# Expert output accumulation overlapped across two tiles with a per-tile wait table, destination rows computed on the Vector engine, and routing-phase loads reordered

A Trainium2 kernel in raw Bass, reviewed for correctness before it was run.

## The reference

~~~python
import numpy as np
import jax
import jax.numpy as jnp
def _softmax(x, axis=-1):
    return jax.nn.softmax(x, axis=axis)
def _gelu(x):
    return jax.nn.gelu(x, approximate=True)
def _silu(x):
    return jax.nn.silu(x)
def _sigmoid(x):
    return jax.nn.sigmoid(x)
def _layernorm(x, axis=-1, eps=1e-05):
    m = jnp.mean(x, axis=axis, keepdims=True)
    v = jnp.var(x, axis=axis, keepdims=True)
    return (x - m) / jnp.sqrt(v + eps)
def _scatter_add(tgt, idx, src, axis=0):
    return tgt.at[idx].add(src)
def _segment_sum(src, seg, n):
    return jax.ops.segment_sum(src, seg, n)
kernel_name = 'mk_seq_preln_d1_jaxref_r8_403096'
def setup_inputs(seed: int=0):
    np.random.seed(seed)
    _w = jnp.asarray
    def _L0_attn_setup():
        import jax, jax.numpy as jnp
        import numpy as np
        import math
        B, S, E, H = (2, 256, 128, 8)
        Dh = E // H
        def _pos_encoding(s, e):
            pos = jnp.arange(s, dtype=jnp.float32)[:, None]
            div = jnp.exp(jnp.arange(0, e, 2, dtype=jnp.float32) * (-math.log(10000.0) / e))
            pe = jnp.zeros((s, e), jnp.float32)
            pe = pe.at[:, 0::2].set(jnp.sin(pos * div))
            pe = pe.at[:, 1::2].set(jnp.cos(pos * div))
            return pe
        def _rel_shift(ps):
            b, h, s1, s2 = ps.shape
            padded = jnp.pad(ps, ((0, 0), (0, 0), (0, 0), (1, 0)))
            return padded.reshape(b, h, s2 + 1, s1)[:, :, 1:, :].reshape(b, h, s1, s2)
        def _forward(inputs, ln_gamma, ln_beta, Wq, bq, Wk, bk, Wv, bv, Wp, u_bias, v_bias, Wo, bo):
            b, s, e = inputs.shape
            mu = inputs.mean(-1, keepdims=True)
            var = inputs.var(-1, keepdims=True)
            xn = (inputs - mu) / jnp.sqrt(var + 1e-05) * ln_gamma + ln_beta
            xh = xn.reshape(b, s, H, Dh)
            q = xh @ Wq + bq
            k = xh @ Wk + bk
            v = xh @ Wv + bv
            pe = _pos_encoding(s, e).reshape(s, H, Dh)
            p = pe @ Wp
            content = jnp.einsum('bqhd,bkhd->bhqk', q + u_bias, k)
            pos_score = jnp.einsum('bqhd,khd->bhqk', q + v_bias, p)
            pos_score = _rel_shift(pos_score)
            score = (content + pos_score) / jnp.sqrt(jnp.float32(e))
            attn = jax.nn.softmax(score, axis=-1)
            ctx = jnp.einsum('bhqk,bkhd->bqhd', attn, v).reshape(b, s, e)
            return ctx @ Wo + bo
        key = jax.random.key(seed)
        ks = jax.random.split(key, 9)
        g = lambda k, shp: jax.random.normal(k, shp, jnp.float32) * 0.02
        return {'inputs': jax.random.normal(ks[0], (B, S, E), jnp.float32), 'ln_gamma': jnp.ones((E,), jnp.float32), 'ln_beta': jnp.zeros((E,), jnp.float32), 'Wq': g(ks[1], (Dh, Dh)), 'bq': jnp.zeros((Dh,), jnp.float32), 'Wk': g(ks[2], (Dh, Dh)), 'bk': jnp.zeros((Dh,), jnp.float32), 'Wv': g(ks[3], (Dh, Dh)), 'bv': jnp.zeros((Dh,), jnp.float32), 'Wp': g(ks[4], (Dh, Dh)), 'u_bias': g(ks[5], (H, Dh)), 'v_bias': g(ks[6], (H, Dh)), 'Wo': g(ks[7], (E, E)), 'bo': jnp.zeros((E,), jnp.float32)}
    _L0_attn_in = _L0_attn_setup()
    def _L0_ffn_setup():
        import jax, jax.numpy as jnp
        import numpy as np
        SQRT_2_PI = 0.7978845608028654
        GELU_COEF = 0.044715
        LN_EPS = 1e-06
        TOP_K = 2
        def gelu_kernel(x):
            inner = SQRT_2_PI * (x + GELU_COEF * x ** 3)
            return 0.5 * x * (1.0 + jnp.tanh(inner))
        key = jax.random.key(seed)
        ks = jax.random.split(key, 8)
        B, S, D, F, E = (2, 256, 128, 512, 8)
        s = lambda d: 1.0 / np.sqrt(d)
        return {'x': jax.random.normal(ks[0], (B, S, D), jnp.float32), 'Wr1': jax.random.normal(ks[1], (D, D // 2), jnp.float32) * s(D), 'br1': jnp.zeros((D // 2,), jnp.float32), 'ln_scale': jnp.ones((D // 2,), jnp.float32), 'ln_bias': jnp.zeros((D // 2,), jnp.float32), 'Wr2': jax.random.normal(ks[2], (D // 2, E), jnp.float32) * s(D // 2), 'br2': jnp.zeros((E,), jnp.float32), 'W1': jax.random.normal(ks[3], (E, D, 2 * F), jnp.float32) * s(D), 'b1': jnp.zeros((E, 2 * F), jnp.float32), 'W2': jax.random.normal(ks[4], (E, F, D), jnp.float32) * s(F), 'b2': jnp.zeros((E, D), jnp.float32)}
    _L0_ffn_in = _L0_ffn_setup()
    _d = {'L0_attn_inputs': _L0_attn_in['inputs'], 'L0_attn_ln_gamma': _L0_attn_in['ln_gamma'], 'L0_attn_ln_beta': _L0_attn_in['ln_beta'], 'L0_attn_Wq': _L0_attn_in['Wq'], 'L0_attn_bq': _L0_attn_in['bq'], 'L0_attn_Wk': _L0_attn_in['Wk'], 'L0_attn_bk': _L0_attn_in['bk'], 'L0_attn_Wv': _L0_attn_in['Wv'], 'L0_attn_bv': _L0_attn_in['bv'], 'L0_attn_Wp': _L0_attn_in['Wp'], 'L0_attn_u_bias': _L0_attn_in['u_bias'], 'L0_attn_v_bias': _L0_attn_in['v_bias'], 'L0_attn_Wo': _L0_attn_in['Wo'], 'L0_attn_bo': _L0_attn_in['bo'], 'L0_ffn_Wr1': _L0_ffn_in['Wr1'], 'L0_ffn_br1': _L0_ffn_in['br1'], 'L0_ffn_ln_scale': _L0_ffn_in['ln_scale'], 'L0_ffn_ln_bias': _L0_ffn_in['ln_bias'], 'L0_ffn_Wr2': _L0_ffn_in['Wr2'], 'L0_ffn_br2': _L0_ffn_in['br2'], 'L0_ffn_W1': _L0_ffn_in['W1'], 'L0_ffn_b1': _L0_ffn_in['b1'], 'L0_ffn_W2': _L0_ffn_in['W2'], 'L0_ffn_b2': _L0_ffn_in['b2']}
    _x0 = _d['L0_attn_inputs']
    _d['L0_attn_inputs'] = jax.random.normal(jax.random.fold_in(jax.random.key(seed), 1), (8, 1024, 128), dtype=_x0.dtype)
    del _x0
    return _d
def reference(L0_attn_inputs, L0_attn_ln_gamma, L0_attn_ln_beta, L0_attn_Wq, L0_attn_bq, L0_attn_Wk, L0_attn_bk, L0_attn_Wv, L0_attn_bv, L0_attn_Wp, L0_attn_u_bias, L0_attn_v_bias, L0_attn_Wo, L0_attn_bo, L0_ffn_Wr1, L0_ffn_br1, L0_ffn_ln_scale, L0_ffn_ln_bias, L0_ffn_Wr2, L0_ffn_br2, L0_ffn_W1, L0_ffn_b1, L0_ffn_W2, L0_ffn_b2):
    def _L0_attn_ref(inputs, ln_gamma, ln_beta, Wq, bq, Wk, bk, Wv, bv, Wp, u_bias, v_bias, Wo, bo):
        import jax, jax.numpy as jnp
        import numpy as np
        import math
        B, S, E, H = (2, 256, 128, 8)
        Dh = E // H
        def _pos_encoding(s, e):
            pos = jnp.arange(s, dtype=jnp.float32)[:, None]
            div = jnp.exp(jnp.arange(0, e, 2, dtype=jnp.float32) * (-math.log(10000.0) / e))
            pe = jnp.zeros((s, e), jnp.float32)
            pe = pe.at[:, 0::2].set(jnp.sin(pos * div))
            pe = pe.at[:, 1::2].set(jnp.cos(pos * div))
            return pe
        def _rel_shift(ps):
            b, h, s1, s2 = ps.shape
            padded = jnp.pad(ps, ((0, 0), (0, 0), (0, 0), (1, 0)))
            return padded.reshape(b, h, s2 + 1, s1)[:, :, 1:, :].reshape(b, h, s1, s2)
        def _forward(inputs, ln_gamma, ln_beta, Wq, bq, Wk, bk, Wv, bv, Wp, u_bias, v_bias, Wo, bo):
            b, s, e = inputs.shape
            mu = inputs.mean(-1, keepdims=True)
            var = inputs.var(-1, keepdims=True)
            xn = (inputs - mu) / jnp.sqrt(var + 1e-05) * ln_gamma + ln_beta
            xh = xn.reshape(b, s, H, Dh)
            q = xh @ Wq + bq
            k = xh @ Wk + bk
            v = xh @ Wv + bv
            pe = _pos_encoding(s, e).reshape(s, H, Dh)
            p = pe @ Wp
            content = jnp.einsum('bqhd,bkhd->bhqk', q + u_bias, k)
            pos_score = jnp.einsum('bqhd,khd->bhqk', q + v_bias, p)
            pos_score = _rel_shift(pos_score)
            score = (content + pos_score) / jnp.sqrt(jnp.float32(e))
            attn = jax.nn.softmax(score, axis=-1)
            ctx = jnp.einsum('bhqk,bkhd->bqhd', attn, v).reshape(b, s, e)
            return ctx @ Wo + bo
        return _forward(inputs, ln_gamma, ln_beta, Wq, bq, Wk, bk, Wv, bv, Wp, u_bias, v_bias, Wo, bo)
    def _L0_ffn_ref(x, Wr1, br1, ln_scale, ln_bias, Wr2, br2, W1, b1, W2, b2):
        import jax, jax.numpy as jnp
        import numpy as np
        SQRT_2_PI = 0.7978845608028654
        GELU_COEF = 0.044715
        LN_EPS = 1e-06
        TOP_K = 2
        def gelu_kernel(x):
            inner = SQRT_2_PI * (x + GELU_COEF * x ** 3)
            return 0.5 * x * (1.0 + jnp.tanh(inner))
        E = W1.shape[0]
        h = jnp.einsum('bsd,dk->bsk', x, Wr1) + br1
        mu = jnp.mean(h, axis=-1, keepdims=True)
        var = jnp.mean((h - mu) ** 2, axis=-1, keepdims=True)
        h = (h - mu) * jax.lax.rsqrt(var + LN_EPS) * ln_scale + ln_bias
        h = gelu_kernel(h)
        router_logits = jnp.einsum('bsk,ke->bse', h, Wr2) + br2
        routing_probs = jax.nn.softmax(router_logits, axis=-1)
        top_k_probs, top_k_indices = jax.lax.top_k(routing_probs, TOP_K)
        top_k_probs = top_k_probs / jnp.sum(top_k_probs, axis=-1, keepdims=True)
        expert_mask = jnp.sum(jax.nn.one_hot(top_k_indices, E, dtype=x.dtype) * top_k_probs[..., None], axis=-2)
        output = jnp.zeros_like(x)
        for e in range(E):
            x12 = jnp.einsum('bsd,df->bsf', x, W1[e]) + b1[e]
            x1, x2 = jnp.split(x12, 2, axis=-1)
            g = x1 * gelu_kernel(x2)
            y = jnp.einsum('bsf,fd->bsd', g, W2[e]) + b2[e]
            output = output + y * expert_mask[:, :, e][:, :, None]
        return output
    x = L0_attn_inputs
    x = x + _L0_attn_ref(_layernorm(x, axis=-1), L0_attn_ln_gamma, L0_attn_ln_beta, L0_attn_Wq, L0_attn_bq, L0_attn_Wk, L0_attn_bk, L0_attn_Wv, L0_attn_bv, L0_attn_Wp, L0_attn_u_bias, L0_attn_v_bias, L0_attn_Wo, L0_attn_bo)
    x = x + _L0_ffn_ref(_layernorm(x, axis=-1), L0_ffn_Wr1, L0_ffn_br1, L0_ffn_ln_scale, L0_ffn_ln_bias, L0_ffn_Wr2, L0_ffn_br2, L0_ffn_W1, L0_ffn_b1, L0_ffn_W2, L0_ffn_b2)
    return x
_drawn_inputs = setup_inputs
def setup_inputs(seed=0):
    import zlib
    import numpy as np
    out = dict(_drawn_inputs(seed))
    spreads = {'L0_attn_ln_gamma': (1.0, 0.6),
     'L0_attn_ln_beta': (0.0, 0.585),
     'L0_attn_bq': (0.0, 0.8),
     'L0_attn_bk': (0.0, 2.0),
     'L0_attn_bv': (0.0, 0.1),
     'L0_attn_bo': (0.0, 0.1),
     'L0_ffn_br1': (0.0, 0.1),
     'L0_ffn_ln_scale': (1.0, 0.2),
     'L0_ffn_ln_bias': (0.0, 0.1),
     'L0_ffn_br2': (0.0, 0.1),
     'L0_ffn_b1': (0.0, 0.1),
     'L0_ffn_b2': (0.0, 0.1)}
    factors = {'L0_attn_Wq': 8.0,
     'L0_attn_Wk': 8.0,
     'L0_attn_Wv': 5.541,
     'L0_attn_Wp': 46.883,
     'L0_attn_u_bias': 26.954,
     'L0_attn_v_bias': 173.546}
    for name, (base, spread) in spreads.items():
        noise = np.random.default_rng([zlib.crc32(name.encode()), seed]).standard_normal(out[name].shape)
        drawn = base * np.exp(spread * noise) if base else spread * noise
        out[name] = jnp.asarray(drawn.astype(out[name].dtype))
    for name, factor in factors.items():
        out[name] = (out[name] * factor).astype(out[name].dtype)
    return out
~~~

## The kernel before

This version passed the check below.

Parts that the change does not touch are left out, as marked.

~~~python
from contextlib import ExitStack
import concourse.bass as bass
from concourse import mybir
F32, F32R, BF16 = mybir.dt.float32, mybir.dt.float32r, mybir.dt.bfloat16
I32, U32 = mybir.dt.int32, mybir.dt.uint32
ALU = mybir.AluOpType
ACT = mybir.ActivationFunctionType
AX = mybir.AxisListType
B, S, E, H = 8, 1024, 128, 8
D = E // H
P = 128
NB = S // P
SCALE = float(E) ** -0.5
LN_EPS = 1e-5
FAR = -1.0e30
HALF = 512
HPB = S // HALF
S1U = NB * HPB + HPB
S2U = NB + 1
S1_BUFS = 3
RING = 4
LATE = 2
SLOTS = 4
AHEAD = 2
FEAT = 2 * D
KROWS = 3 * FEAT
MROW = KROWS
STK = 6 * 16
STRIPS = 4
VW = 32
RH = 64
NX = 8
TOPK = 2
F = 512
ROUTER_EPS = 1e-6
TOKENS = B * S
HALVES = 2
ROWS = HALVES * P
REGION = TOKENS + ROWS
ROW = E + 4
TILES = TOPK * TOKENS // ROWS + NX
TABLE = TILES + 4
TURNS = 4
CHUNKS = F // P
UNROLL = 4
def known(eng, value):
    return value if isinstance(value, int) else eng.to_reg(value)
def batches(nc, eng):
    return nc.Fori(0, B, engines=[eng.engine], hint_back_edge=True)
def attention_phase(nc, dram):
    ctx = ExitStack()
    with ctx:
        def sb(name, shape, dt=F32):
            return ctx.enter_context(nc.sbuf_tensor(name, shape, dt))
        def pb(name, shape):
            return ctx.enter_context(nc.psum_tensor(name, shape, F32))
        def sem(name):
            return ctx.enter_context(nc.semaphore(name))
# ... lines 59 to 79 left out
        QL, QU, K = (sb(n, [P, SLOTS, S], F32R) for n in ("QL", "QU", "K"))
# ... lines 81 to 115 left out
        LN_N, LOW_N, POS_N, NORM_N, HI_N, RS_N = 3 * NB, 8, 8, 5, 8, 7
        E_AT = [1, 2, 4, 6, 7, 8, 9, 10]
        E_N, PIECES = E_AT[-1], len(E_AT)
        M_ORDER = {(h, u): name for h in range(H) for u, name in ((1, "row"), (3, "context"))}
        M_ORDER.update({(1, 5): "project 1", (1, 7): "shifted 1", (6, 6): "values 0"})
        W_ORDER = {(1, 0): "turn 0", (1, 2): "turn 1", (1, 4): "project 0", (1, 6): "shifted 0", (6, 5): "super", (6, 7): "values 1"}
        SPREAD = {"super": ((6, 0), (6, 2), (6, 4), (6, 5))}
        PARTS = {**{place: (name, 0, 1) for order in (M_ORDER, W_ORDER) for place, name in order.items() if name not in SPREAD},
                 **{place: (name, i, len(places)) for name, places in SPREAD.items() for i, place in enumerate(places)}}
        HIGH_AT = ((2, 5), (2, 6), (3, 0), (3, 1), (4, 1), (4, 2))
        LOW_AT = ((2, 6), (2, 7), (3, 1), (3, 2), (4, 2), (4, 3), (4, 4), (4, 6))
        UPPER_AT = ((4, 3), (4, 5))
        POSITIONS_AT = ((2, 7), (2, 8), (3, 1), (3, 3), (3, 5), (3, 7), (5, 2), (5, 4))
        NORMALIZE_AT = (1, 4, 5, 6, 7)
        COPIES = ("values 0", "values 1", "turn 0", "turn 1", "shifted 0", "shifted 1")
        M_PLACES = sorted(M_ORDER)
        M_PRO, M_N = 5, len(M_PLACES)
        M_IDX = {place: n for n, place in enumerate(M_PLACES)}
        M_OF = {M_ORDER[place]: n for place, n in M_IDX.items()}
        W_OF = {W_ORDER[place]: n for n, place in enumerate(sorted(W_ORDER))}
        W_PRO, W_N = 1, len(W_ORDER)
        PLACES = {"c": ((0, 0), (1, 0)), "k": ((2, 0),), "gl": ((0, 1),), "gu": ((1, 1),)}
        ST_N = 16 * 2 * sum(len(p) for p in PLACES.values())
        STORE_AT = {(3, 0): ("c", 0), (3, 2): ("c", 1), (3, 4): ("k", 0), (4, 4): ("gl", 0), (4, 7): ("gu", 0)}
        READY = {"c": 2, "k": 4, "gl": 6, "gu": 8}
        PAIRS_AT = {1: (-1, 6), 4: (0, 0), 6: (0, 2), 8: (0, 4)}
        def stored_to(nb, op, low, row):
            return dram["operands"][bass.ds(nb % 2, 1), op, :, 2 * low + row, :, :].rearrange("o h d s -> (o h) d s")
        DVE_SET, DVE_BIAS, POOL_SET = 13, 11, 15
        D_W, D_CST = 16 * 8, 16 * 5
# ... lines 146 to 149 left out
        def _(sp):
            sp.dma_start(xt[:, :, :], dram["x"][0].rearrange("(t p) e -> p t e", p=P)).then_inc(d_x, 16)
            for t, n in ((w_q, "wq"), (w_k, "wk"), (w_v, "wv"), (w_p, "wp"), (w_o, "wo")):
                sp.dma_start(t[:, :], dram[n]).then_inc(d_w, 16)
            sp.dma_start(cols[:, :], dram["cols"]).then_inc(d_w, 16)
            sp.dma_start(vu[:, :], dram["vu"]).then_inc(d_w, 16)
            sp.dma_start(bo_rows[:, :], dram["bo"].partition_broadcast(P)).then_inc(d_w, 16)
            for i, t in enumerate(rot):
                sp.dma_start(t[:, :], dram["rot"][i]).then_inc(d_cst, 16)
# ... lines 159 to 639 left out
        def _(v):
# ... lines 641 to 736 left out
            v.memset(K[MROW:MROW + 1, :, :].bitcast(F32), 1.0).then_inc(set_dve, 1)
            v.wait_ge(d_w, D_W)
            v.tensor_tensor(bias_qv[:, :], cols[:, 2:3], vu[:, 0:1], ALU.add).then_inc(set_dve, 1)
            v.tensor_tensor(bias_qu[:, :], cols[:, 2:3], vu[:, 1:2], ALU.add).then_inc(set_dve, 1)
            v.memset(bv_wide[:, :], 1.0).then_inc(set_dve, 1)
            v.wait_ge(set_dve, 10)
            v.tensor_scalar(bv_wide[:, :], bv_wide[:, :], cols[:, 4:5], None, ALU.mult).then_inc(set_dve, 1)
            for t in range(NB):
                normalize(0, t)
            v.wait_ge(d_cst, D_CST)
            v.tensor_copy(parts["pe"][0][:, :], g_lo[:, 0:S]).then_inc(set_dve, 1)
            v.wait_ge(set_dve, 12)
            v.tensor_tensor(parts["pe"][1][:, :], g_lo[:, 0:S], parts["pe"][0][:, :].bitcast(F32), ALU.subtract).then_inc(set_dve, 1)
            v.wait_ge(set_dve, DVE_SET)
            v.wait_ge(set_pool, POOL_SET)
# ... lines 752 to 817 left out
def att_layout(i):
# ... lines 819 to 826 left out
    return {"x": a["inputs"][:B], "wq": diag(a["Wq"]), "wk": diag(a["Wk"]), "wv": diag(a["Wv"]), "wp": diag(a["Wp"].T),
            "wo": a["Wo"], "cols": np.stack([a["ln_gamma"], a["ln_beta"], np.tile(a["bq"], H), np.tile(a["bk"], H), np.tile(a["bv"], H)], 1),
            "vu": np.stack([a["v_bias"].reshape(-1), a["u_bias"].reshape(-1)], 1),  "bo": a["bo"],
            "rot": rot, "to_upper": to_upper, "pe": pe, "hsum": hsum}
def expert_tensors(nc, ctx):
    def sb(name, shape, dt=F32):
        return ctx.enter_context(nc.sbuf_tensor(name, shape, dt))
    return {"w1": sb("w1_all", [P, NX * 2 * F]), "w2": sb("w2_all", [P, NX * (F // P) * E]),
            "b1": sb("b1_all", [P, NX * 2 * CHUNKS]), "b2": sb("b2_all", [P, NX * E]),
            "ident": sb("ident_f", [P, P]),
            "tile_expert": sb("tile_expert", [P, TABLE]),
            "expert_no": sb("expert_no", [1, TABLE], I32), "row_no": sb("row_no", [1, TABLE], I32)}
def routing_phase(nc, dram, keep):
    ctx = ExitStack()
    with ctx:
        def sb(name, shape, dt=F32):
            return ctx.enter_context(nc.sbuf_tensor(name, shape, dt))
        def sem(name):
            return ctx.enter_context(nc.semaphore(name))
        wr1, wr2 = sb("wr1", [P, RH]), sb("wr2", [RH, NX])
        br1, lns, lnb, br2 = sb("br1", [P, RH]), sb("lns", [P, RH]), sb("lnb", [P, RH]), sb("br2", [P, NX])
# ... lines 848 to 859 left out
        oh, both = sb("oh", [P, NB, TOPK, NX]), sb("both", [P, NB, NX], BF16)
        pos, prod, posf = sb("pos", [P, NB, NX]), sb("prod", [P, NB, TOPK, NX]), sb("posf", [P, NB, TOPK])
        carry = sb("carry", [P, NX])
        start = sb("start", [P, NX])
        cnt, ti32, tiles = sb("cnt", [P, NX]), sb("ti32", [P, NX], I32), sb("tiles", [P, NX])
        cum, tno = sb("cum", [P, NX]), sb("tno", [P, TABLE])
        past, used = sb("past", [P, TABLE, NX - 1], BF16), sb("used", [P, TABLE, NX - 1], BF16)
        first, cap = sb("first", [P, TABLE]), sb("cap", [P, TABLE])
        padrow, padi = sb("padrow", [P, HALVES, ROW]), sb("padi", [1, NX], I32)
        ex, gd = sb("ex", [P, NB]), sb("gd", [P, NB])
        def pb(name, shape):
            return ctx.enter_context(nc.psum_tensor(name, shape, F32))
        pT, pH, pG = pb("pT", [P, S]), pb("pH", [P, NB * RH]), pb("pG", [RH, S])
        pL, pR = pb("pL", [P, NB * NX]), pb("pR", [P, NB * NX + NX])
        d_w, d_big = sem("router_in"), sem("experts_in")
        d_x = [sem(f"x_in_r{i}") for i in range(UNROLL)]
        setp, setd = sem("set_pool_r"), sem("set_dve_r")
        a_dve, a_rs, a_tr, a_ev = sem("a_dve"), sem("a_rs"), sem("a_tr"), sem("a_ev")
        b_h, b_dve, b_rs, b_gelu, b_gt, b_gev, b_lg = (sem(n) for n in ("b_h", "b_dve", "b_rs", "b_gelu", "b_gt", "b_gev", "b_lg"))
        c_dve, c_rank, rows_free = sem("c_dve"), sem("c_rank"), sem("rows_free")
        scat = [sem(f"scattered{i}") for i in range(2)]
        t_dve, t_exp, t_pad = sem("t_dve"), sem("t_exp"), sem("t_pad")
        block = ctx.enter_context(nc.Block())
        A_N, A_STATS = 2 * NB + NB + 1, 2 * NB
        B_STATS, B_N = 1 + 2 * NB, 1 + 2 * NB + NB + 2
        C_N, C_BOTH, C_DLT = 1 + 2 * NB + 5 + 5 + 4, 1 + 2 * NB + 5, 2 + 2 * NB
        SCAT_N = 16 * NB * TOPK
        D_W, SETP, SETD = 16 * 6, 9, 3
        D_BIG = 16 * (2 * NX + 2)
        @block.sync
        def _(sp):
            for t, n in ((wr1, "wr1"), (wr2, "wr2")):
                sp.dma_start(t[:, :], dram[n]).then_inc(d_w, 16)
            for t, n in ((br1, "br1"), (lns, "lns"), (lnb, "lnb"), (br2, "br2")):
                sp.dma_start(t[:, :], dram[n].partition_broadcast(P)).then_inc(d_w, 16)
            def load(nb, k):
                sp.dma_start(xb[k][:, :, :], dram["x2s"][bass.ds(nb % B + 1, 1)].rearrange("o (t p) e -> p (o t) e", p=P)).then_inc(d_x[k], 16)
            for k in range(UNROLL):
                load(k, k)
            for e in range(NX):
                sp.dma_start(keep["w1"][:, 2 * F * e:2 * F * (e + 1)], dram["w1"][e]).then_inc(d_big, 16)
                sp.dma_start(keep["w2"][:, F * e:F * (e + 1)].rearrange("p (c d) -> p c d", d=E),
                             dram["w2"][e].rearrange("(c p) d -> p c d", p=P)).then_inc(d_big, 16)
            sp.dma_start(keep["b1"][:, :], dram["b1"]).then_inc(d_big, 16)
            sp.dma_start(keep["b2"][:, :], dram["b2"].partition_broadcast(P)).then_inc(d_big, 16)
            with sp.Fori(0, B // UNROLL) as it:
                for k in range(UNROLL):
                    nb = it * UNROLL + k
                    sp.wait_ge(d_w, D_W)
                    sp.wait_ge(a_dve, known(sp, nb * A_N + A_N))
                    load(nb + UNROLL, k)
            for k in range(UNROLL):
                sp.wait_ge(d_x[k], (B // UNROLL + 1) * 16)
            sp.wait_ge(d_big, D_BIG)
            sp.wait_ge(t_dve, 1)
            for e in range(NX):
                row = nc.values_load(padi[0:1, e:e + 1], engines=(mybir.EngineType.SP,), min_val=0, max_val=NX * REGION - ROWS,
                                     skip_runtime_bounds_check_because="a region has room for every token and a tile")
                sp.dma_start(dram["xs"][bass.ds(row, ROWS), :].rearrange("(a p) r -> p a r", p=P), padrow[:, :, :]).then_inc(t_pad, 16)
            sp.wait_ge(t_pad, 16 * NX)
        @block.gpsimd
        def _(po):
            po.memset(ident[:, :], 0.0).then_inc(setp, 1)
            po.memset(tri[:, :], 1.0).then_inc(setp, 1)
            po.memset(mhalf[:, :], -0.5).then_inc(setp, 1)
            po.iota(iota8[:, :], pattern=[[1, NX]], base=0, channel_multiplier=0, allow_small_or_imprecise_dtypes=True).then_inc(setp, 1)
            po.iota(rows[UNROLL - 1][:, :, E], pattern=[[P, NB]], base=0, channel_multiplier=1, allow_small_or_imprecise_dtypes=True).then_inc(setp, 1)
            po.iota(carry[:, :], pattern=[[REGION, NX]], base=0, channel_multiplier=0, allow_small_or_imprecise_dtypes=True).then_inc(setp, 1)
            po.iota(tno[:, :], pattern=[[1, TABLE]], base=0, channel_multiplier=0, allow_small_or_imprecise_dtypes=True).then_inc(setp, 1)
            po.wait_ge(setp, 7)
            po.affine_select(out=ident[:, :], in_=ident[:, :], compare_op=ALU.not_equal, fill=1.0, base=0,
                             pattern=[[-1, P]], channel_multiplier=1).then_inc(setp, 1)
            po.affine_select(out=tri[:, :], in_=tri[:, :], compare_op=ALU.is_gt, fill=0.0, base=0,
                             pattern=[[1, P]], channel_multiplier=-1).then_inc(setp, 1)
            def rstd(done, out, var, eps, stats, stats_n, nb):
                have, mine = known(po, stats_n), known(po, nb * 2 + 1)
                po.wait_ge(setp, SETP)
                po.wait_ge(stats, have)
                po.tensor_scalar(out[:, :], var[:, :, 1], eps, None, ALU.add).then_inc(done, 1)
                po.wait_ge(done, mine)
                po.tensor_tensor(out[:, :], out[:, :], mhalf[:, :], ALU.pow).then_inc(done, 1)
# ... lines 941 to 949 left out
            with po.Fori(0, B // UNROLL) as it:
                for k in range(UNROLL):
                    nb = it * UNROLL + k
                    rstd_b(nb + 1)
                    placed = known(po, nb * C_N + C_N)
                    po.wait_ge(setp, SETP)
                    po.wait_ge(c_dve, placed)
                    for t in range(NB):
# ... lines 958 to 962 left out
                        for j in range(TOPK):
                            po.indirect_dma_start(dram["xs"], bass.IndirectOffsetOnAxis(idx[k][:, t, j:j + 1], 0),
                                                  rows[k][:, t, :], None).then_inc(scat[k % 2], 16)
                for k in range(2):
                    po.wait_ge(scat[k], (it + 1) * (2 * SCAT_N))
                po.sem_inc(rows_free, 1)
        @block.tensor
        def _(pe):
            pe.wait_ge(d_w, D_W)
            pe.wait_ge(setp, SETP)
            pe.wait_ge(setd, SETD)
            def turn(nb, k):
                pe.wait_ge(a_dve, nb * A_N + A_N)
                if not (isinstance(nb, int) and nb == 0):
                    pe.wait_ge(a_ev, nb * 2)
# ... lines 978 to 987 left out
            def logits(nb):
                active, read = known(pe, nb + 1), known(pe, nb * 2)
                pe.wait_ge(setd, SETD)
                pe.wait_ge(b_gelu, active)
                if not (isinstance(nb, int) and nb == 0):
# ... lines 993 to 997 left out
                if not (isinstance(nb, int) and nb == 0):
                    pe.wait_ge(c_dve, (nb - 1) * C_N + 1)
                for t in range(NB):
                    mm = pe.matmul(pL[:, NX * t:NX * t + NX], gT[:, P * t:P * t + P], wr2[:, :], start=True, stop=True)
                mm.then_inc(b_lg, 1)
            def ranks(nb):
                pe.wait_ge(c_dve, nb * C_N + C_BOTH)
                pe.matmul(pR[:, 0:NB * NX], tri[:, :], both[:, :, :].rearrange("p t e -> p (t e)"), start=True, stop=False, skip_group_check=True)
                for t in range(NB - 1):
# ... lines 1007 to 1026 left out
        def _(act):
            act.wait_ge(setp, SETP)
            def turned(nb):
                act.wait_ge(a_tr, nb + 1)
                if not (isinstance(nb, int) and nb == 0):
                    act.wait_ge(b_h, nb)
                for i in range(2):
                    act.activation(hT[:, 512 * i:512 * i + 512], pT[:, 512 * i:512 * i + 512], ACT.Copy).then_inc(a_ev, 1)
            def gelu(nb):
                act.wait_ge(b_dve, nb * B_N + B_N)
                if not (isinstance(nb, int) and nb == 0):
# ... lines 1038 to 1056 left out
        def _(v):
# ... lines 1058 to 1088 left out
            def b1(nb):
# ... lines 1090 to 1093 left out
                v.tensor_tensor(hr[:, :, :], pH[:, :].rearrange("p (t e) -> p t e", e=RH),
                                br1[:, :].unsqueeze(1).to_broadcast([P, NB, RH]), ALU.add).then_inc(b_dve, 1)
                v.wait_ge(setp, SETP)
                v.wait_ge(b_dve, bias)
                for t in range(NB):
                    v.bn_stats(st2[:, t, :], hr[:, t, :]).then_inc(b_dve, 1)
                v.wait_ge(setp, SETP)
                v.wait_ge(b_dve, have)
                for t in range(NB):
                    v.bn_aggr(mv2[:, t, :], st2[:, t, :]).then_inc(b_dve, 1)
            def b2(nb):
                v.wait_ge(b_rs, nb * 2 + 2)
                for t in range(NB):
                    v.tensor_scalar(hr[:, t, :], hr[:, t, :], mv2[:, t, 0:1], rs2[:, t:t + 1], ALU.subtract, ALU.mult).then_inc(b_dve, 1)
                v.wait_ge(b_dve, nb * B_N + B_STATS + NB)
                v.tensor_tensor(hr[:, :, :], hr[:, :, :], lns[:, :].unsqueeze(1).to_broadcast([P, NB, RH]), ALU.mult).then_inc(b_dve, 1)
                v.wait_ge(b_dve, nb * B_N + B_STATS + NB + 1)
                v.tensor_tensor(hr[:, :, :], hr[:, :, :], lnb[:, :].unsqueeze(1).to_broadcast([P, NB, RH]), ALU.add).then_inc(b_dve, 1)
            def c1(nb, k):
# ... lines 1113 to 1116 left out
                biased, best = known(v, at + 1), known(v, at + 1 + NB)
                v.wait_ge(setp, SETP)
                v.wait_ge(c_dve, biased)
                for t in range(NB):
                    v.max(mx[:, t, :], lg[:, t, :]).then_inc(c_dve, 1)
                v.wait_ge(setp, SETP)
                v.wait_ge(c_dve, best)
                for t in range(NB):
                    v.max_index(mi[:, t, :], mx[:, t, :], lg[:, t, :]).then_inc(c_dve, 1)
                v.tensor_tensor(dlt[:, :], mx[:, :, 1], mx[:, :, 0], ALU.subtract).then_inc(c_dve, 1)
                v.wait_ge(c_dve, at + 2 + 2 * NB)
                v.tensor_copy(xf[:, :, :], mi[:, :, 0:TOPK]).then_inc(c_dve, 1)
                v.wait_ge(c_dve, at + 3 + 2 * NB)
                v.tensor_copy(rows[k][:, :, E + 1], xf[:, :, 0]).then_inc(c_dve, 1)
                v.tensor_tensor(oh[:, :, :, :], xf[:, :, :].unsqueeze(3).to_broadcast([P, NB, TOPK, NX]),
                                iota8[:, :].unsqueeze(1).unsqueeze(1).to_broadcast([P, NB, TOPK, NX]), ALU.is_equal).then_inc(c_dve, 1)
                v.wait_ge(c_dve, at + 5 + 2 * NB)
                v.tensor_tensor(both[:, :, :], oh[:, :, 0, :], oh[:, :, 1, :], ALU.add).then_inc(c_dve, 1)
            def c2(nb, k):
                at = nb * C_N + C_BOTH
                v.wait_ge(c_rank, nb + 1)
                v.tensor_tensor(pos[:, :, :], pR[:, 0:NB * NX].rearrange("p (t e) -> p t e", e=NX),
                                carry[:, :].unsqueeze(1).to_broadcast([P, NB, NX]), ALU.add).then_inc(c_dve, 1)
                v.wait_ge(c_dve, at + 1)
                v.tensor_tensor(carry[:, :], carry[:, :], pR[:, NB * NX:NB * NX + NX], ALU.add).then_inc(c_dve, 1)
                v.wait_ge(c_dve, at + 2)
                v.tensor_tensor(prod[:, :, :, :], oh[:, :, :, :], pos[:, :, :].unsqueeze(2).to_broadcast([P, NB, TOPK, NX]), ALU.mult).then_inc(c_dve, 1)
                v.wait_ge(c_dve, at + 3)
                v.tensor_reduce(posf[:, :, :], prod[:, :, :, :], AX.X, ALU.add).then_inc(c_dve, 1)
                v.wait_ge(c_dve, at + 4)
                v.tensor_copy(idx[k][:, :, :], posf[:, :, :]).then_inc(c_dve, 1)
                v.wait_ge(t_exp, nb + 1)
                v.tensor_scalar(gd[:, :], ex[:, :], 1.0, None, ALU.add).then_inc(c_dve, 1)
                v.wait_ge(c_dve, at + 6)
                v.reciprocal(gd[:, :], gd[:, :]).then_inc(c_dve, 1)
                v.wait_ge(c_dve, at + 7)
                v.tensor_tensor(rows[k][:, :, E + 2], ex[:, :], gd[:, :], ALU.mult).then_inc(c_dve, 1)
                v.wait_ge(c_dve, at + 8)
                v.tensor_tensor(rows[k][:, :, E + 3], gd[:, :], rows[k][:, :, E + 2], ALU.subtract).then_inc(c_dve, 1)
            a1(0, 0, 0)
            a2(0, 0, False)
# ... lines 1158 to 1163 left out
            with v.Fori(0, B // UNROLL) as it:
                for k in range(UNROLL):
# ... lines 1166 to 1171 left out
                    a2(nb + 3, (k + 3) % UNROLL)
            v.wait_ge(setp, SETP)
            v.wait_ge(c_dve, B * C_N)
            v.tensor_copy(padi[:, :], carry[0:1, :]).then_inc(t_dve, 1)
            v.tensor_scalar(start[:, :], iota8[:, :], float(REGION), None, ALU.mult).then_inc(t_dve, 1)
            v.wait_ge(t_dve, 2)
            v.tensor_tensor(cnt[:, :], carry[:, :], start[:, :], ALU.subtract).then_inc(t_dve, 1)
            v.wait_ge(t_dve, 3)
            v.tensor_scalar(ti32[:, :], cnt[:, :], float(ROWS - 1), None, ALU.add).then_inc(t_dve, 1)
            v.wait_ge(t_dve, 4)
            v.tensor_scalar(ti32[:, :], ti32[:, :], ROWS.bit_length() - 1, None, ALU.arith_shift_right).then_inc(t_dve, 1)
            v.wait_ge(t_dve, 5)
            v.tensor_copy(tiles[:, :], ti32[:, :]).then_inc(t_dve, 1)
# ... lines 1185 to 1190 left out
            every = lambda a: a.unsqueeze(1).to_broadcast([P, TABLE, NX - 1])
            v.tensor_tensor(past[:, :, :], tno[:, :].unsqueeze(2).to_broadcast([P, TABLE, NX - 1]), every(cum[:, 0:NX - 1]), ALU.is_ge).then_inc(t_dve, 1)
            v.wait_ge(t_dve, 15)
            v.tensor_reduce(keep["tile_expert"][:, :], past[:, :, :], AX.X, ALU.add).then_inc(t_dve, 1)
            v.tensor_tensor(used[:, :, :], past[:, :, :], every(tiles[:, 0:NX - 1]), ALU.mult).then_inc(t_dve, 1)
            v.wait_ge(t_dve, 17)
            v.tensor_reduce(first[:, :], used[:, :, :], AX.X, ALU.add).then_inc(t_dve, 1)
            v.tensor_scalar(cap[:, :], keep["tile_expert"][:, :], float(NX - 1), -float(REGION), ALU.subtract, ALU.mult).then_inc(t_dve, 1)
            v.wait_ge(t_dve, 19)
            v.tensor_tensor(first[:, :], tno[:, :], first[:, :], ALU.subtract).then_inc(t_dve, 1)
            v.tensor_scalar(cap[:, :], cap[:, :], cnt[:, NX - 1:NX], None, ALU.add).then_inc(t_dve, 1)
            v.wait_ge(t_dve, 21)
            v.tensor_scalar(first[:, :], first[:, :], float(ROWS), None, ALU.mult).then_inc(t_dve, 1)
            v.wait_ge(t_dve, 22)
            v.tensor_tensor(first[:, :], first[:, :], cap[:, :], ALU.min).then_inc(t_dve, 1)
            v.wait_ge(t_dve, 23)
            v.tensor_scalar(cap[:, :], keep["tile_expert"][:, :], float(REGION), None, ALU.mult).then_inc(t_dve, 1)
            v.wait_ge(t_dve, 24)
            v.tensor_tensor(keep["row_no"][:, :], first[0:1, :], cap[0:1, :], ALU.add).then_inc(t_dve, 1)
            v.tensor_copy(keep["expert_no"][:, :], keep["tile_expert"][0:1, :]).then_inc(t_dve, 1)
            v.wait_ge(t_dve, 26)
def expert_phase(nc, dram, keep):
    ctx = ExitStack()
    with ctx:
        def sb(name, shape, dt=F32):
            return ctx.enter_context(nc.sbuf_tensor(name, shape, dt))
        def pb(name, shape):
            return ctx.enter_context(nc.psum_tensor(name, shape, F32))
        def sem(name):
            return ctx.enter_context(nc.semaphore(name))
# ... lines 1221 to 1227 left out
        own, gate = [sb(f"own{i}", [P, HALVES]) for i in range(TURNS)], [sb(f"gate{i}", [P, HALVES]) for i in range(TURNS)]
        dst = [sb(f"dst{i}", [P, HALVES], U32) for i in range(TURNS)]
        pad_slot = sb("pad_slot", [P, TURNS * HALVES])
        pLin, pGate = [pb(f"pLin{i}", [P, 2, ROWS]) for i in two], [pb(f"pGate{i}", [P, 2, ROWS]) for i in two]
        pTurn = pb("pTurn", [P, ROWS])
        pY = [pb(f"pY{i}", [P, HALVES, E]) for i in two]
        x_in = [sem(f"rows_in{i}") for i in range(TURNS)]
        x_tr, x_hi, x_lo, up_gate, up_lin = (sem(n) for n in ("x_turned", "x_high", "x_low", "gate_up", "linear_up"))
        w_hi, w_lo = sem("w1_high"), sem("w1_low")
        gelu, prod, choice, places = (sem(n) for n in ("gelu_done", "product_done", "gate_chosen", "places"))
        down, y_done, going, scaled, adding = (sem(n) for n in ("down_done", "y_done", "going", "y_scaled", "tile_to_add"))
        y_out = sem("y_added")
        Y_N = HALVES * 16
        block = ctx.enter_context(nc.Block())
        STEPS = TILES // TURNS
        def load_experts(engine, i, n):
            return nc.values_load_multi_w_load_instructions(keep["expert_no"][0:1, bass.ds(i, n)], engines=(engine,), min_val=0, max_val=NX - 1,
                                                            skip_runtime_bounds_check_because="a count of the seven first experts")[1]
        def steps(eng, step):
            for k in range(TURNS):
                step(0, k)
            with eng.Fori(1, STEPS) as it:
                for k in range(TURNS):
                    step(it, k)
        @block.sync
        def _(sp):
            def load(i, k):
                row = nc.values_load(keep["row_no"][0:1, bass.ds(i, 1)], engines=(mybir.EngineType.SP,), min_val=0, max_val=NX * REGION - ROWS,
                                     skip_runtime_bounds_check_because="a tile of a region")
                sp.dma_start(xg[k][:, :, :], dram["xs"][bass.ds(row, ROWS), :].rearrange("(a p) r -> p a r", p=P)).then_inc(x_in[k], 16)
            def step(it, k):
                i = it * TURNS + k
                sp.wait_ge(x_tr, known(sp, i + 1))
                sp.wait_ge(places, known(sp, i + 1))
                sp.wait_ge(choice, known(sp, 2 * i + 2))
                load(i + TURNS, k)
            for k in range(TURNS):
                load(k, k)
            steps(sp, step)
            for k in range(TURNS):
                sp.wait_ge(x_in[k], (STEPS + 1) * 16)
        @block.gpsimd
        def _(po):
            def place(it, k):
                loaded = known(po, it * 16 + 16)
                po.wait_ge(going, 2)
                po.wait_ge(x_in[k], loaded)
                for a in range(HALVES):
                    at = k * HALVES + a
                    last = po.tensor_scalar(dst[k][:, a:a + 1], xg[k][:, a, E:E + 1], pad_slot[:, at:at + 1], None, ALU.max)
                last.then_inc(places, 1)
            def step(it, k):
                i = it * TURNS + k
                place(it + (k + 1) // TURNS, (k + 1) % TURNS)
                tile = known(po, i + 1)
                po.wait_ge(places, tile)
                po.wait_ge(scaled, tile)
                if not (isinstance(i, int) and i == 0):
                    po.wait_ge(y_out, i * Y_N)
                po.sem_inc(adding, 1)
                for a in range(HALVES):
                    po.indirect_dma_start(dram["out"], bass.IndirectOffsetOnAxis(dst[k][:, a:a + 1], 0), yb[k][:, a, :], None,
                                          compute_op=ALU.add).then_inc(y_out, 16)
            po.sem_inc(going, 1)
            po.iota(pad_slot[:, :], pattern=[[P, TURNS * HALVES]], base=0, channel_multiplier=1, allow_small_or_imprecise_dtypes=True).then_inc(going, 1)
            place(0, 0)
            steps(po, step)
            po.wait_ge(y_out, TILES * Y_N)
        @block.tensor
        def _(pe):
            def turn(it, k):
                pe.wait_ge(x_in[k], it * 16 + 16)
                for a in range(HALVES):
                    mm = pe.transpose(pTurn[:, P * a:P * a + P], xg[k][:, a, 0:E], ident[:, :])
                mm.then_inc(x_tr, 1)
            def up(k, pair):
                for half, banks, done in ((1, pGate, up_gate), (0, pLin, up_lin)):
# ... lines 1305 to 1309 left out
            def out(k, ex):
                for a in range(HALVES):
                    for c in range(CHUNKS):
                        mm = pe.matmul(pY[k % 2][:, a, :], g[k % 2][:, c, P * a:P * a + P], keep["w2"][:, bass.ds(ex * F + c * E, E)],
                                       start=(c == 0), stop=(c == CHUNKS - 1))
                mm.then_inc(down, 1)
            def step(it, k):
                i = it * TURNS + k
                if k == 0:
# ... lines 1319 to 1321 left out
                for pair in two:
                    pe.wait_ge(prod, i * CHUNKS + 2 * pair + 2)
                    up(k + 1, pair)
                turn(it + (k + 2) // TURNS, (k + 2) % TURNS)
# ... lines 1326 to 1334 left out
        def _(act):
# ... lines 1336 to 1338 left out
            def weights(k, ex):
                act.activation(w1[k % 2][0][:, :], keep["w1"][:, bass.ds(ex * (2 * F), 2 * F)], ACT.Copy).then_inc(w_hi, 1)
            def gelus(i, k, ex):
                for c in range(CHUNKS):
                    if c % 2 == 0:
                        act.wait_ge(up_gate, i * 2 + c // 2 + 1)
                    act.activation(gl[k % 2][:, c, :], pGate[c // 2][:, c % 2, :], ACT.Gelu_apprx_tanh,
                                   bias=keep["b1"][:, bass.ds(ex * (2 * CHUNKS) + (CHUNKS + c), 1)]).then_inc(gelu, 1)
            def scale(i, k):
                act.wait_ge(y_done, i + 1)
                for a in range(HALVES):
                    out = act.activation(yb[k][:, a, :], yb[k][:, a, :], ACT.Copy, scale=gate[k][:, a:a + 1])
                out.then_inc(scaled, 1)
            def step(it, k):
                i = it * TURNS + k
                if k == 0:
# ... lines 1355 to 1369 left out
        def _(v):
            def low(i, k):
                v.wait_ge(x_hi, i + 1)
                v.tensor_tensor(xT[k % 2][1][:, :], pTurn[:, :], xT[k % 2][0][:, :].bitcast(F32), ALU.subtract).then_inc(x_lo, 1)
            def weights(i, k, ex):
                v.wait_ge(w_hi, i + 1)
                v.tensor_tensor(w1[k % 2][1][:, :], keep["w1"][:, bass.ds(ex * (2 * F), 2 * F)], w1[k % 2][0][:, :].bitcast(F32), ALU.subtract).then_inc(w_lo, 1)
            def products(i, k, ex):
                for c in range(CHUNKS):
                    if c % 2 == 0:
                        v.wait_ge(up_lin, i * 2 + c // 2 + 1)
                    v.wait_ge(gelu, i * CHUNKS + c + 1)
                    v.scalar_tensor_tensor(g[k % 2][:, c, :], pLin[c // 2][:, c % 2, :], keep["b1"][:, bass.ds(ex * (2 * CHUNKS) + c, 1)],
                                           gl[k % 2][:, c, :], ALU.add, ALU.mult).then_inc(prod, 1)
            def choose(it, k):
                i = it * TURNS + k
                if not (isinstance(it, int) and it == 0):
                    v.wait_ge(y_out, (i - TURNS + 1) * Y_N)
                v.scalar_tensor_tensor(own[k][:, :], xg[k][:, :, E + 1], keep["tile_expert"][:, bass.ds(i, 1)], xg[k][:, :, E + 3],
                                       ALU.is_equal, ALU.mult).then_inc(choice, 1)
                v.wait_ge(choice, 2 * i + 1)
                v.tensor_tensor(gate[k][:, :], own[k][:, :], xg[k][:, :, E + 2], ALU.add).then_inc(choice, 1)
            def step(it, k):
                i = it * TURNS + k
                if k == 0:
                    step.experts = load_experts(mybir.EngineType.DVE, i, TURNS + 2)
                weights(i + 2, k, step.experts[k + 2])
                products(i + 1, k + 1, step.experts[k + 1])
                choose(it + (k + 1) // TURNS, (k + 1) % TURNS)
                low(i + 2, k)
                v.wait_ge(down, i + 1)
                v.tensor_tensor(yb[k][:, :, :], pY[k % 2][:, :, :], keep["b2"][:, bass.ds(step.experts[k] * E, E)].unsqueeze(1).to_broadcast([P, HALVES, E]), ALU.add).then_inc(y_done, 1)
            ex = load_experts(mybir.EngineType.DVE, 0, 2)
            for k in two:
                weights(k, k, ex[k])
                low(k, k)
            products(0, 0, ex[0])
            choose(0, 0)
            steps(v, step)
def ffn_layout(i):
    import numpy as np
    a = {k[7:]: np.asarray(v) for k, v in i.items() if k.startswith("L0_ffn_")}
    return {"wr1": a["Wr1"], "br1": a["br1"], "lns": a["ln_scale"], "lnb": a["ln_bias"], "wr2": a["Wr2"], "br2": a["br2"],
            "w1": a["W1"], "w2": a["W2"], "b1": a["b1"].reshape(-1, P).T, "b2": a["b2"].reshape(-1)}
def kernel(**inputs):
    import numpy as np
    import concourse.bacc as bacc
# ... lines 1417 to 1419 left out
    dram = {k: nc.dram_tensor("in_" + k, v.shape, F32, kind="ExternalInput").ap() for k, v in arrays.items()}
    dram["x2s"] = nc.dram_tensor("out", [B + 1, S, E], F32, kind="ExternalOutput").ap()
    dram["out"] = dram["x2s"].rearrange("b s e -> (b s) e")
    dram["operands"] = nc.dram_tensor("split_operands", [2, 3, H, 4, D, S], F32).ap()
    dram["xs"] = nc.dram_tensor("routed_rows", [NX * REGION, ROW], F32).ap()
# ... lines 1425 to 1431 left out
~~~

## The change

The change lets the scatter-add of one expert tile run beside that of the previous tile when both belong to the same expert, since an expert sees each token only once. Additions alternate between two semaphores, and a table `add_after`, built in the routing phase, tells the Pool engine how far the other semaphore must have come before each tile. The destination row numbers move from Pool to the Vector engine's `choose`, next to the gate computation. In the routing phase the first activation load goes out first, and the large expert weights are spread over the batches instead of being queued ahead of the activation loads.

~~~diff
--- before.py
+++ after.py
@@ -42,8 +42,9 @@
 TABLE = TILES + 4
 TURNS = 4
 CHUNKS = F // P
 UNROLL = 4
+ADD_N = HALVES * 16
 def known(eng, value):
     return value if isinstance(value, int) else eng.to_reg(value)
 def batches(nc, eng):
     return nc.Fori(0, B, engines=[eng.engine], hint_back_edge=True)
@@ -834,8 +835,9 @@
     return {"w1": sb("w1_all", [P, NX * 2 * F]), "w2": sb("w2_all", [P, NX * (F // P) * E]),
             "b1": sb("b1_all", [P, NX * 2 * CHUNKS]), "b2": sb("b2_all", [P, NX * E]),
             "ident": sb("ident_f", [P, P]),
             "tile_expert": sb("tile_expert", [P, TABLE]),
+            "add_after": sb("add_after", [1, TABLE], I32),
             "expert_no": sb("expert_no", [1, TABLE], I32), "row_no": sb("row_no", [1, TABLE], I32)}
 def routing_phase(nc, dram, keep):
     ctx = ExitStack()
     with ctx:
@@ -865,8 +867,9 @@
         cum, tno = sb("cum", [P, NX]), sb("tno", [P, TABLE])
         past, used = sb("past", [P, TABLE, NX - 1], BF16), sb("used", [P, TABLE, NX - 1], BF16)
         first, cap = sb("first", [P, TABLE]), sb("cap", [P, TABLE])
         padrow, padi = sb("padrow", [P, HALVES, ROW]), sb("padi", [1, NX], I32)
+        before, changed = sb("before", [1, TABLE]), sb("changed", [1, TABLE - 2])
         ex, gd = sb("ex", [P, NB]), sb("gd", [P, NB])
         def pb(name, shape):
             return ctx.enter_context(nc.psum_tensor(name, shape, F32))
         pT, pH, pG = pb("pT", [P, S]), pb("pH", [P, NB * RH]), pb("pG", [RH, S])
@@ -883,32 +886,31 @@
         A_N, A_STATS = 2 * NB + NB + 1, 2 * NB
         B_STATS, B_N = 1 + 2 * NB, 1 + 2 * NB + NB + 2
         C_N, C_BOTH, C_DLT = 1 + 2 * NB + 5 + 5 + 4, 1 + 2 * NB + 5, 2 + 2 * NB
         SCAT_N = 16 * NB * TOPK
-        D_W, SETP, SETD = 16 * 6, 9, 3
+        D_W, SETP, SETD = 16 * 6, 10, 3
         D_BIG = 16 * (2 * NX + 2)
         @block.sync
         def _(sp):
+            def load(nb, k):
+                sp.dma_start(xb[k][:, :, :], dram["x2s"][nb % B + 1].rearrange("(t p) e -> p t e", p=P)).then_inc(d_x[k], 16)
+            load(0, 0)
             for t, n in ((wr1, "wr1"), (wr2, "wr2")):
                 sp.dma_start(t[:, :], dram[n]).then_inc(d_w, 16)
             for t, n in ((br1, "br1"), (lns, "lns"), (lnb, "lnb"), (br2, "br2")):
                 sp.dma_start(t[:, :], dram[n].partition_broadcast(P)).then_inc(d_w, 16)
-            def load(nb, k):
-                sp.dma_start(xb[k][:, :, :], dram["x2s"][bass.ds(nb % B + 1, 1)].rearrange("o (t p) e -> p (o t) e", p=P)).then_inc(d_x[k], 16)
-            for k in range(UNROLL):
+            for k in range(1, UNROLL):
                 load(k, k)
-            for e in range(NX):
-                sp.dma_start(keep["w1"][:, 2 * F * e:2 * F * (e + 1)], dram["w1"][e]).then_inc(d_big, 16)
-                sp.dma_start(keep["w2"][:, F * e:F * (e + 1)].rearrange("p (c d) -> p c d", d=E),
-                             dram["w2"][e].rearrange("(c p) d -> p c d", p=P)).then_inc(d_big, 16)
+            sp.wait_ge(d_w, D_W)
+            for nb in range(B):
+                sp.wait_ge(a_dve, nb * A_N + A_N)
+                load(nb + UNROLL, nb % UNROLL)
+                sp.wait_ge(c_dve, nb * C_N + 1)
+                sp.dma_start(keep["w1"][:, 2 * F * nb:2 * F * (nb + 1)], dram["w1"][nb]).then_inc(d_big, 16)
+                sp.dma_start(keep["w2"][:, F * nb:F * (nb + 1)].rearrange("p (c d) -> p c d", d=E),
+                             dram["w2"][nb].rearrange("(c p) d -> p c d", p=P)).then_inc(d_big, 16)
             sp.dma_start(keep["b1"][:, :], dram["b1"]).then_inc(d_big, 16)
             sp.dma_start(keep["b2"][:, :], dram["b2"].partition_broadcast(P)).then_inc(d_big, 16)
-            with sp.Fori(0, B // UNROLL) as it:
-                for k in range(UNROLL):
-                    nb = it * UNROLL + k
-                    sp.wait_ge(d_w, D_W)
-                    sp.wait_ge(a_dve, known(sp, nb * A_N + A_N))
-                    load(nb + UNROLL, k)
             for k in range(UNROLL):
                 sp.wait_ge(d_x[k], (B // UNROLL + 1) * 16)
             sp.wait_ge(d_big, D_BIG)
             sp.wait_ge(t_dve, 1)
@@ -925,9 +927,10 @@
             po.iota(iota8[:, :], pattern=[[1, NX]], base=0, channel_multiplier=0, allow_small_or_imprecise_dtypes=True).then_inc(setp, 1)
             po.iota(rows[UNROLL - 1][:, :, E], pattern=[[P, NB]], base=0, channel_multiplier=1, allow_small_or_imprecise_dtypes=True).then_inc(setp, 1)
             po.iota(carry[:, :], pattern=[[REGION, NX]], base=0, channel_multiplier=0, allow_small_or_imprecise_dtypes=True).then_inc(setp, 1)
             po.iota(tno[:, :], pattern=[[1, TABLE]], base=0, channel_multiplier=0, allow_small_or_imprecise_dtypes=True).then_inc(setp, 1)
-            po.wait_ge(setp, 7)
+            po.iota(before[:, :], pattern=[[ADD_N, TABLE // 2], [0, 2]], base=-ADD_N, channel_multiplier=0, allow_small_or_imprecise_dtypes=True).then_inc(setp, 1)
+            po.wait_ge(setp, 8)
             po.affine_select(out=ident[:, :], in_=ident[:, :], compare_op=ALU.not_equal, fill=1.0, base=0,
                              pattern=[[-1, P]], channel_multiplier=1).then_inc(setp, 1)
             po.affine_select(out=tri[:, :], in_=tri[:, :], compare_op=ALU.is_gt, fill=0.0, base=0,
                              pattern=[[1, P]], channel_multiplier=-1).then_inc(setp, 1)
@@ -1207,9 +1210,16 @@
             v.tensor_scalar(cap[:, :], keep["tile_expert"][:, :], float(REGION), None, ALU.mult).then_inc(t_dve, 1)
             v.wait_ge(t_dve, 24)
             v.tensor_tensor(keep["row_no"][:, :], first[0:1, :], cap[0:1, :], ALU.add).then_inc(t_dve, 1)
             v.tensor_copy(keep["expert_no"][:, :], keep["tile_expert"][0:1, :]).then_inc(t_dve, 1)
-            v.wait_ge(t_dve, 26)
+            v.tensor_tensor(changed[:, :], keep["tile_expert"][0:1, 1:TABLE - 1], keep["tile_expert"][0:1, 0:TABLE - 2], ALU.subtract).then_inc(t_dve, 1)
+            v.wait_ge(t_dve, 27)
+            v.tensor_scalar(changed[:, :], changed[:, :], 1.0, float(ADD_N), ALU.min, ALU.mult).then_inc(t_dve, 1)
+            v.wait_ge(t_dve, 28)
+            v.tensor_tensor(changed[:, :], changed[:, :], before[:, 2:TABLE], ALU.add).then_inc(t_dve, 1)
+            v.wait_ge(t_dve, 29)
+            v.tensor_scalar(keep["add_after"][:, 1:TABLE - 1], changed[:, :], 1.0, None, ALU.max).then_inc(t_dve, 1)
+            v.wait_ge(t_dve, 30)
 def expert_phase(nc, dram, keep):
     ctx = ExitStack()
     with ctx:
         def sb(name, shape, dt=F32):
@@ -1233,12 +1243,11 @@
         pY = [pb(f"pY{i}", [P, HALVES, E]) for i in two]
         x_in = [sem(f"rows_in{i}") for i in range(TURNS)]
         x_tr, x_hi, x_lo, up_gate, up_lin = (sem(n) for n in ("x_turned", "x_high", "x_low", "gate_up", "linear_up"))
         w_hi, w_lo = sem("w1_high"), sem("w1_low")
-        gelu, prod, choice, places = (sem(n) for n in ("gelu_done", "product_done", "gate_chosen", "places"))
-        down, y_done, going, scaled, adding = (sem(n) for n in ("down_done", "y_done", "going", "y_scaled", "tile_to_add"))
-        y_out = sem("y_added")
-        Y_N = HALVES * 16
+        gelu, prod, choice = (sem(n) for n in ("gelu_done", "product_done", "gate_chosen"))
+        down, y_done, going, scaled, adding = (sem(n) for n in ("down_done", "y_done", "pad_slots", "y_scaled", "tile_to_add"))
+        y_out = [sem(f"y_added{i}") for i in two]
         block = ctx.enter_context(nc.Block())
         STEPS = TILES // TURNS
         def load_experts(engine, i, n):
             return nc.values_load_multi_w_load_instructions(keep["expert_no"][0:1, bass.ds(i, n)], engines=(engine,), min_val=0, max_val=NX - 1,
@@ -1257,43 +1266,37 @@
                 sp.dma_start(xg[k][:, :, :], dram["xs"][bass.ds(row, ROWS), :].rearrange("(a p) r -> p a r", p=P)).then_inc(x_in[k], 16)
             def step(it, k):
                 i = it * TURNS + k
                 sp.wait_ge(x_tr, known(sp, i + 1))
-                sp.wait_ge(places, known(sp, i + 1))
-                sp.wait_ge(choice, known(sp, 2 * i + 2))
+                sp.wait_ge(choice, known(sp, 3 * i + 3))
                 load(i + TURNS, k)
             for k in range(TURNS):
                 load(k, k)
             steps(sp, step)
             for k in range(TURNS):
                 sp.wait_ge(x_in[k], (STEPS + 1) * 16)
         @block.gpsimd
         def _(po):
-            def place(it, k):
-                loaded = known(po, it * 16 + 16)
-                po.wait_ge(going, 2)
-                po.wait_ge(x_in[k], loaded)
-                for a in range(HALVES):
-                    at = k * HALVES + a
-                    last = po.tensor_scalar(dst[k][:, a:a + 1], xg[k][:, a, E:E + 1], pad_slot[:, at:at + 1], None, ALU.max)
-                last.then_inc(places, 1)
             def step(it, k):
                 i = it * TURNS + k
-                place(it + (k + 1) // TURNS, (k + 1) % TURNS)
-                tile = known(po, i + 1)
-                po.wait_ge(places, tile)
-                po.wait_ge(scaled, tile)
-                if not (isinstance(i, int) and i == 0):
-                    po.wait_ge(y_out, i * Y_N)
+                if k == 0:
+                    step.after = nc.values_load_multi_w_load_instructions(
+                        keep["add_after"][0:1, bass.ds(i, TURNS)], engines=(mybir.EngineType.Pool,), min_val=1, max_val=TILES * ADD_N,
+                        skip_runtime_bounds_check_because="at least one addition, at most all")[1]
+                po.wait_ge(choice, known(po, 3 * i + 3))
+                po.wait_ge(scaled, known(po, i + 1))
+                if not (isinstance(it, int) and i < 2):
+                    po.wait_ge(y_out[k % 2], it * (2 * ADD_N) + k // 2 * ADD_N)
+                if not (isinstance(it, int) and i < 1):
+                    po.wait_ge(y_out[(k + 1) % 2], step.after[k])
                 po.sem_inc(adding, 1)
                 for a in range(HALVES):
                     po.indirect_dma_start(dram["out"], bass.IndirectOffsetOnAxis(dst[k][:, a:a + 1], 0), yb[k][:, a, :], None,
-                                          compute_op=ALU.add).then_inc(y_out, 16)
-            po.sem_inc(going, 1)
+                                          compute_op=ALU.add).then_inc(y_out[k % 2], 16)
             po.iota(pad_slot[:, :], pattern=[[P, TURNS * HALVES]], base=0, channel_multiplier=1, allow_small_or_imprecise_dtypes=True).then_inc(going, 1)
-            place(0, 0)
             steps(po, step)
-            po.wait_ge(y_out, TILES * Y_N)
+            for i in two:
+                po.wait_ge(y_out[i], TILES // 2 * ADD_N)
         @block.tensor
         def _(pe):
             def turn(it, k):
                 pe.wait_ge(x_in[k], it * 16 + 16)
@@ -1383,12 +1386,13 @@
                                            gl[k % 2][:, c, :], ALU.add, ALU.mult).then_inc(prod, 1)
             def choose(it, k):
                 i = it * TURNS + k
                 if not (isinstance(it, int) and it == 0):
-                    v.wait_ge(y_out, (i - TURNS + 1) * Y_N)
+                    v.wait_ge(y_out[k % 2], it * (2 * ADD_N) + (k // 2 - 1) * ADD_N)
                 v.scalar_tensor_tensor(own[k][:, :], xg[k][:, :, E + 1], keep["tile_expert"][:, bass.ds(i, 1)], xg[k][:, :, E + 3],
                                        ALU.is_equal, ALU.mult).then_inc(choice, 1)
-                v.wait_ge(choice, 2 * i + 1)
+                v.tensor_tensor(dst[k][:, :], xg[k][:, :, E], pad_slot[:, k * HALVES:(k + 1) * HALVES], ALU.max).then_inc(choice, 1)
+                v.wait_ge(choice, 3 * i + 2)
                 v.tensor_tensor(gate[k][:, :], own[k][:, :], xg[k][:, :, E + 2], ALU.add).then_inc(choice, 1)
             def step(it, k):
                 i = it * TURNS + k
                 if k == 0:
@@ -1403,8 +1407,9 @@
             for k in two:
                 weights(k, k, ex[k])
                 low(k, k)
             products(0, 0, ex[0])
+            v.wait_ge(going, 1)
             choose(0, 0)
             steps(v, step)
 def ffn_layout(i):
     import numpy as np
~~~

## The check

The check is the build for the chip, then a run in the instruction-level simulator with its race detector on. The run must end, and the outputs must be finite and agree with the reference within bounds. The ways it can end:

A. it passes
B. a data race: two accesses to the same memory (SBUF, PSUM or DRAM) that nothing orders, a PSUM bank conflict among them
C. a semaphore race: a wait that different increments can meet, or an increment or clear that is not ordered with a wait and can change what the wait sees
D. deadlock or hang: instructions wait on each other for ever, whether the build finds the cycle, the simulator stops, or the run times out
E. NaN or inf turns up in an output or on the way
F. wrong values: finite, but they differ from the reference by more than the check allows
G. a read of memory that was never written or still holds another tile's data, or an access out of bounds
H. the build refuses the kernel: no space, an operand or instruction that the hardware rules do not allow, or a check of the builder such as low-precision accumulation
I. the chip stops the program with an error

## The review, before the run

**Addition order in `out`.** Tile i = 4·it + k adds on `y_out[k % 2]`, with two DMAs of 16, so `ADD_N` = 32.
- The own-parity wait `it * (2 * ADD_N) + k // 2 * ADD_N` equals 32·(i//2), so tile i−2 is complete.
- `before[j]` = 32·(j//2) − 32, and `add_after[i]` uses `before[i+1]`.
- With an expert change, i=1 gives 32, i=2 gives 32, i=3 gives 64 and i=4 gives 64. Each means that tile i−1 is done. `min` with 1.0 covers skipped experts.
- With no change, i≥3 gives the count for tile i−3. Pool already saw that count before issuing tile i−1, so the wait adds nothing and is unambiguous.

At most tiles i−1 and i of one expert are in flight. Their tokens are distinct. Their pad rows differ because `pad_slot` is distinct for each k and a. Rows repeat only at tile i−4, which is finished.

**Least trusted place: the clamp `1.0, None, ALU.max`.** For i=1 and i=2 with no expert change, the raw entry is 0 and becomes 1. About 2048 rows per expert means roughly eight tiles each, so tiles 0–2 almost surely share expert 0 and this case executes.
- At i=1 Pool runs `po.wait_ge(y_out[(k + 1) % 2], step.after[k])`, that is `y_out[0] >= 1`. Tile 0's two indirect DMAs (a=0 and a=1) may both be outstanding, each adding 16 to that semaphore.
- Nothing orders the two completions, and either one alone meets the wait. The Trainium skill's page "DMA: Bandwidth & Descriptors" says same-queue DMAs do not complete in order and that an intermediate count does not say which data landed.
- At i=2 the same holds for `y_out[1] >= 1` and tile 1.
- No data depends on this wait, so values stay right, but it is a wait that different increments can meet. Every other DMA wait shown uses a full group count (`D_W`, `D_CST`, `D_BIG`, per-slot `x_in` and `d_x`). This is the only partial one.

**Uninitialised word.** `add_after[:, 1:TABLE - 1]` leaves index 0 unwritten, yet the first `bass.ds(i, TURNS)` load covers 0..3. The loaded register is never used, because i<1 skips the wait, and the word is int32. Only a strict never-written check would object.

**Reuse of `dst`, `own`, `gate`, `yb`.** `choose` waits `it*64 + (k//2-1)*32`, which is the count for tile i−4. Tile i−2's increments start only after Pool has seen that same count, so the wait is unique. The last `choose` (i=72) needs 1120 of 1152, which is reachable. Pool's final wait of 36·32 = 1152 is exact.

**`choice`.** There are three increments per tile. SP and Pool wait 3i+3, and the gate waits 3i+2, which covers `own`. `xg` is ready for the new `dst` read through the same `low` chain that `own` already used. `pad_slot` is ordered by `v.wait_ge(going, 1)`.

**Deadlock.** `choose(i)` runs in DVE step i−1, before `y_done(i)`, so Pool's new wait on `choice` adds no cycle.

**Routing loads.** Each `d_x[k]` gets three loads, 48 in all, matching its final wait. SP issues load nb+4 before waiting on `c_dve` for batch nb, so nothing visible in the batch pipeline starves. `d_big` is 16·18 as before.

**Setup and table counts.** `setp` is eight, then two selects, for 10. `t_dve` goes from 26 to 30 with each step waited. `before[:, 2:TABLE]` and `changed` are both 74 wide.

**Build.** The two-dimensional iota pattern gives 38·2 = 76 elements into a flat row, which should be accepted. The SBUF growth is under 1 KiB per partition.

**Numerics.** Row numbers and counts are exact in fp32. The order of additions between experts is kept.

Chances: A 34%, B 5%, C 44%, D 3%, E 1%, F 2%, G 8%, H 3%, I 0%.

Forecast: C

## The result

The version read memory that it had not written, or went out of bounds.

~~~text
RuntimeError: Attempt to read data for sbuf tensor add_after (id: 76) accessed memory that's potentially conflicting with
  - t3 (line 55, 
~~~

## Why

The table `add_after` has `TABLE` words. `TILES` is 2·8192/256 + 8 = 72, so `TABLE` is 76. Only one instruction writes the table:

`v.tensor_scalar(keep["add_after"][:, 1:TABLE - 1], changed[:, :], 1.0, None, ALU.max).then_inc(t_dve, 1)`

It writes words 1 to 74. Words 0 and 75 are never written by any line shown.

Only Pool reads the table, through `keep["add_after"][0:1, bass.ds(i, TURNS)]`, and only where `k == 0`. `steps` first calls `step(0, k)`, so the first load has i = 0 and covers words 0 to 3. Word 0 is therefore read without ever having been written. The loop runs `it` from 1 to 17, so later loads start at 4, 8, … 68 and end at word 71. Word 75 is never read, and word 0 is the only bad word.

The message says that the read of `add_after` meets memory "potentially conflicting with" `t3 (line 55, `. Counting from the diff's first hunk, which starts at line 42 and gains one line, line 55 of the new file is `return ctx.enter_context(nc.sbuf_tensor(name, shape, dt))` in `attention_phase`. So `t3` is an SBUF tensor of the attention phase. Its bytes passed to `add_after` after that phase's `ExitStack` closed. On this reading, words 1 to 74 were claimed by the Vector write, and word 0 still counted as `t3`'s.

The neighbouring tables support this reading. `expert_no` and `row_no` are written over their full width, are loaded into registers too (`row_no` one word at a time), and passed in the version before.

In Pool's program order the load comes before every wait on `y_out`. It comes as soon as the Pool engine reaches its first step, so nothing later in the expert phase had to go wrong first.

No repair is shown. A small one that the evidence supports, not run, is to write word 0 beside the others, in the form already used there:

`v.tensor_scalar(keep["add_after"][:, 0:1], keep["tile_expert"][0:1, 0:1], 1.0, None, ALU.max).then_inc(t_dve, 1)`

It would stand just before the last wait, which would become `v.wait_ge(t_dve, 31)`. `tile_expert` is complete by then, since `v.wait_ge(t_dve, 17)` covers it. The result lies between 1 and 7, within `min_val=1`. This removes the unwritten read itself. It changes no result, because the first register of the first load is never waited on.

The semaphore split, the `dst` computation in `choose`, the `choice` counts and the reordered routing loads have no part in this message.

The evidence leaves three things open. The message is cut off and names neither the instruction nor the address. The lines that declare `t3` and fix the order of allocation are left out. The run stopped here, so it is not known whether the version would pass once word 0 is written; in particular the waits for a count of 1 at tiles 1 and 2 remain untested.

## On a chip

By the code, this read would do no harm on a chip: the load would put stale bytes in a register, and for tile 0 the test `if not (isinstance(it, int) and i < 1)` leaves out the only wait that uses it. This rests on the code alone; no chip run is shown.

## The review in hindsight

The review named the cause and chose another letter. It wrote that index 0 is unwritten "yet the first `bass.ds(i, TURNS)` load covers 0..3", then set it aside: "The loaded register is never used, because i<1 skips the wait, and the word is int32. Only a strict never-written check would object." G got 8%.

That step asked whether the value matters, while the check objects to the read itself. Being int32 answers only the fear of a NaN. It says nothing about bytes that still belong to an earlier tensor, and `attention_phase` allocates its tensors inside an `ExitStack` that closes before the expert phase.

Order was also left out of account. The load in `step(0, 0)` stands ahead of every `y_out` wait on Pool, on a path taken without condition. The semaphore suspicion starts only with tile 1. Even with both suspicions held equal, the read comes first in Pool's program order.

The case for C, the waits for a count of 1 while two DMAs of 16 may be in flight, is neither confirmed nor refuted by this run.

## What to carry to other kernels

When a table is filled by one engine and loaded by another in blocks, compare the written index range with the union of all loaded ranges, the first and last block included. A word of such a table whose value is never used is still read by the block load, and the simulator refuses that load if the bytes still belong to a tensor of an earlier phase. When two suspicions compete, place both in program order: on one engine, an unconditional read at the start of a phase is reached before a wait that comes later.
